# A change to a kernel

A Trainium2 kernel in raw Bass. Each change is traced through the code before it is run; then its result is given, and at the end why.

## The kernel

This version passes the check below. Parts that the changes do not touch are left out, as marked.

~~~python
import itertools
from contextlib import ExitStack
import concourse.bass as bass
from concourse import mybir
F32 = mybir.dt.float32
BF16 = mybir.dt.bfloat16
U8 = mybir.dt.uint8
I32 = mybir.dt.int32
U32 = mybir.dt.uint32
ALU = mybir.AluOpType
ACT = mybir.ActivationFunctionType
AX = mybir.AxisListType.X
P = 128
BANK = 512
RSQRT_SEED = 0x5F3759DF
NEWTON = 3
RSQRT_OPS = 3 + 3 * NEWTON
def attention_moe_kernel(nc, x, ctx, Wq, bq, Wk, bk, Wv, bv, Wo, bo, gamma, beta,
                         Wg, W1, W2, W3, Ws1, Ws2, Ws3, out):
    B, S, D = x.shape
    SK = ctx.shape[1]
    HD = Wq.shape[1]
    DH = 64
    NH = HD // DH
    E, _, H = W1.shape
    HS = Ws1.shape[1]
    TOPK = 4
    EPS_LN, EPS_ATT = 1e-5, 1e-3
    T = B * S
    KC = D // P
    HP = HD // P
    HK = NH * SK
    CK = (HK + P - 1) // P
    HKP = CK * P
    BK = B * SK
    HB = BANK // SK
    SB = -(-NH // HB)
    TG = 4
    GT = TG * P
    NT = T // P
    NG = NT // TG
    CAP = 4 * T * TOPK // E
    REG = CAP + P
    DUMMY = E * REG
# ... lines 45 to 57 left out
    EW = 3 * D
    EARLY = 5
# ... lines 60 to 63 left out
    xt = x.rearrange("b s d -> (b s) d")
# ... lines 65 to 69 left out
    with ExitStack() as stack:
        def sb(name, shape, dt=F32, scope=stack):
            return scope.enter_context(nc.sbuf_tensor(name, shape, dt))
        def sem(name):
            return stack.enter_context(nc.semaphore(name))
        big = sb("big", [P, E * EW])
        ew = big[:, :].rearrange("p (e n) -> p e n", e=E)
        a_at = EARLY * EW
        AVO = KC * HK + CK * D
        avo = big[:, a_at:a_at + B * AVO].rearrange("p (b n) -> p b n", b=B)
        A = avo[:, :, 0:KC * HK].rearrange("p b (k n) -> p k b n", k=KC)
# ... lines 81 to 87 stand in the diff
        onesb = sb("onesb", [P, P], BF16)
        iota_e = sb("iota_e", [P, E])
# ... lines 90 to 95 left out
        ln1 = sb("ln1", [P, NT, 2])
        ln1g = sb("ln1g", [P, 2, TG, 2])
# ... lines 98 to 100 left out
        gamma_b = sb("gamma_b", [P, D])
        beta_b = sb("beta_b", [P, D])
        zero = sb("zero", [P, D])
        filler = sb("filler", [P, ROW])
        dummy_rows = sb("dummy_rows", [P, ROW])
# ... lines 106 to 111 stand in the diff
        wk_sb = sb("wk_sb", [P, KC, HD], scope=p0)
        wv_sb = sb("wv_sb", [P, KC, HD], scope=p0)
        wo_sb = sb("wo_sb", [P, HP, D], scope=p0)
        NB = 3 * HP + KC
        bias_rows = sb("bias_rows", [NB, P], scope=p0)
# ... lines 117 to 120 left out
        wq_shift = sb("wq_shift", [P, HP], scope=p0)
        wqT = sb("wqT", [P, HP, D], scope=p0)
        kT = sb("kT", [P, HP, BK], scope=p0)
        vT = sb("vT", [P, HP, BK], scope=p0)
# ... lines 125 to 131 stand in the diff
        sm = sb("sm", [P, 2, HKP])
        pT = sb("pT", [P, 2, CK, P])
        as_k = "p t d -> p (t d)"
        xg_mid = [early[:, i, :, :].rearrange(as_k).rearrange("p (k n) -> p k n", k=KC) for i in range(2)]
# ... lines 136 to 143 left out
        upto = sb("upto", [P, E, E])
# ... lines 145 to 152 left out
        xnT = sb("xnT", [P, 2, KC, P], scope=p1)
        nmax = sb("nmax", [P, 2, NH], scope=p1)
        ssum = sb("ssum", [P, 2, NH], scope=p1)
        sinv = sb("sinv", [P, 2, NH], scope=p1)
# ... lines 157 to 198 left out
        base = sb("base", [P, NT, D])
# ... lines 200 to 212 left out
        def bank(i, n=1):
            return psum[:, i * BANK:(i + n) * BANK]
        scores_ps, pt_ps, o_ps, m_ps = bank(0, 3), bank(3, 3), bank(6), bank(7)
        def head_scores(h0, h1):
# ... lines 217 to 223 stand in the diff
            pt_psum pT_sbuf out_psum res_ready res_stats mv2_ready scaled_ready ln2_step xb_ready x2_ready
# ... lines 225 to 227 left out
            slot_e_ready picked_ready slotf_ready slot_ready pairs_e_ready rows_of_y_ready pair_ready weights_ready
            count_psum tab_step fill_ready tab_psum tab_ready
# ... lines 230 to 235 stand in the diff
        x2_stored = [sem(f"x2_stored{p}") for p in range(2)]
        ld_xg = [sem(f"ld_xg{p}") for p in range(2)]
        ld_x = [sem(f"ld_xblk{i}") for i in range(NX)]
        scattered = [sem(f"scattered{i}") for i in range(NX)]
        ld_x2g = [sem(f"ld_x2g{p}") for p in range(2)]
        base_stored = [sem(f"base_stored{p}") for p in range(2)]
        ld_xg_end = sem("ld_xg_end")
        ld_y = [sem(f"ld_y{p}") for p in range(RING)]
        stored = [sem(f"stored{p}") for p in range(RING)]
        def wait(eng, name, n):
            if not isinstance(n, int) or n > 0:
                eng.wait_ge(s[name] if isinstance(name, str) else name, n)
# ... lines 248 to 263 left out
        def num(j, p, t=None):
            return j * 2 + p if t is None else j * (2 * TG) + (p * TG + t)
        def wrap(n, size):
            return n % size
        def phase1(eng, step, first=1):
# ... lines 269 to 292 left out
        def packed_table(eng, name, row, n):
            assert n // PACK % 2 == 0
            regs = [eng.alloc_register(f"{name}{k}") for k in range(2)]
            def load_turn(i):
                values = {0: eng.snap(regs[0], min_val=0, max_val=2 ** 31 - 1)} if not isinstance(i, int) or i else {}
                def of_block(q):
                    w, byte = (q + PACK) // PACK, (q + PACK) % PACK
                    if w not in values:
                        eng.reg_load([regs[w % 2]], tabp[row:row + 1, bass.ds(i * (n // PACK) + w, 1)])
                        values[w] = eng.snap(regs[w % 2], min_val=0, max_val=2 ** 31 - 1)
# ... lines 303 to 310 stand in the diff
        products += [("a", d, 2 * j + i) for j in range(HP) for d in range(KC) for i in range(2)]
        for d in range(KC):
# ... lines 313 to 322 stand in the diff
                last = max((moved_by[e].index(q) for q in qs if mover[q] == e), default=None)
# ... lines 324 to 330 stand in the diff
            eng.wait_ge(s["p0_dve"], len(moved_by["dve"]))
        def phase1_over(eng):
# ... lines 333 to 337 left out
            eng.wait_ge(s["xnT_sbuf"], NT + 1)
        SP_FILLS, ACT_FILLS = 21, 26
        def fill_lists(eng, parts):
            regs = [eng.alloc_register(f"fill{parts[0][0]}_{k}") for k in range(max(e1 - e0 for e0, e1 in parts))]
            for e0, e1 in parts:
                eng.reg_load(regs[:e1 - e0], fill_at[0:1, e0:e1])
                for r in regs[:e1 - e0]:
                    at = eng.snap(r, min_val=0, max_val=DUMMY - P)
                    eng.dma_start(lists[bass.ds(at, P), :].rearrange("(a b) n -> a (b n)", a=16),
                                  lists[FILLER:FILLER + P, :].rearrange("(a b) n -> a (b n)", a=16)
                                  ).then_inc(s["filled"], 16)
# ... lines 349 to 355 left out
            return 4 if g < MID else 4 + 2 * (g % 2)
# ... lines 357 to 387 stand in the diff
                        at = (2 * k + i) * H
# ... lines 389 to 401 stand in the diff
                    load_x(jn, pn, t)
                if live(j, p):
                    sp.dma_start(y_d[bass.ds(num(j, p, t) * GT, GT), :].rearrange("(p r) d -> p r d", p=P),
                                 zero[:, :].unsqueeze(1).to_broadcast([P, TG, D])).then_inc(s["zeroed"], 16)
# ... lines 406 to 472 left out
            def load_turn(i):
# ... lines 474 to 477 left out
                for q in range(NX):
                    at = sp.snap(first_row[q], min_val=0, max_val=DUMMY)
# ... lines 480 to 519 left out
        def _(pool):
# ... lines 521 to 537 left out
            for rows_sb, at in ((filler, YPAIRS), (dummy_rows, YPAIRS + E * P)):
                pool.iota(rows_sb[:, Y_AT:W_AT], [[P, E]], base=at, channel_multiplier=1, **kw).then_inc(s["consts_raw"], 1)
            pool.affine_select(out=ident[:, :], in_=ident[:, :], compare_op=ALU.not_equal, fill=1.0, base=0,
                               pattern=[[-1, P]], channel_multiplier=1).then_inc(s["consts_raw"], 1)
            pool.affine_select(out=before[:, :], in_=before[:, :], compare_op=ALU.is_gt, fill=0.0, base=0,
# ... lines 543 to 554 stand in the diff
                    tt, k = i // TOPK, i % TOPK
                    pool.indirect_dma_start(
# ... lines 557 to 562 stand in the diff
                    wait(pool, "rows_of_y_ready", num(jh, ph) + 1)
# ... lines 564 to 566 left out
                if live(j, p):
                    wait(pool, "inverted", num(j, p, t) + 1)
                    e3 = sm[:, t % 2, 0:HK].rearrange("p (h k) -> p h k", h=NH)
                    pool.tensor_tensor(e3, e3, sinv[:, t % 2, :].unsqueeze(2).to_broadcast([P, NH, SK]), ALU.mult
                                       ).then_inc(s["probs_ready"], 1)
# ... lines 572 to 594 left out
        def p0_copy(eng, dst, src, bias=None):
# ... lines 596 to 602 left out
        def p0_move(e, q):
            src, kind = p0_bank(q), q[0]
            if kind == "bias":
                return p0_copy(e, biasT[:, :], src[:, 0:NB])
            if kind == "ctx":
                return p0_copy(e, ctxT[:, :, q[1] * SK:(q[1] + 1) * SK],
                               src[:, 0:KC * SK].rearrange("p (k n) -> p k n", k=KC))
            if kind == "wq":
                return nc.scalar.activation(wqT[:, q[1], :], src[:, 0:D], ACT.Copy, accum_out=wq_sum[:, q[1]:q[1] + 1])
            if kind == "k":
                return p0_copy(e, kT[:, q[1], :], src[:, 0:BK], biasT[:, HP + q[1]:HP + q[1] + 1])
            if kind == "v":
                return p0_copy(e, vT[:, q[1], :], src[:, 0:BK], biasT[:, 2 * HP + q[1]:2 * HP + q[1] + 1])
            if kind == "a":
                return p0_copy(e, A[:, q[1], :, q[2] * SK:(q[2] + 1) * SK],
                               src[:, 0:BK].rearrange("p (b n) -> p b n", b=B))
            if kind == "vo":
                return p0_copy(e, voT[:, :, q[2] * SK:(q[2] + 1) * SK],
                               src[:, 0:BK].rearrange("p (b n) -> p b n", b=B), bo_h[:, q[1]:q[1] + 1])
            if kind == "voT":
                _, d, b, c = q
                n = min(4, CK - c)
                return p0_copy(e, VO[:, b, c:c + n, d * P:(d + 1) * P],
                               src[:, 0:n * P].rearrange("p (c n) -> p c n", c=n))
# ... lines 627 to 639 stand in the diff
                wait(act, ld_xin[t], (num(j, p) + 1) * 16)
                nc.scalar.activation(xn[:, t, :], xin[:, t, :], ACT.Identity, scale=ln1g[:, p, t, 0:1],
                                     bias=ln1g[:, p, t, 1:2]).then_inc(s["xn_ready"], 1)
            def move_xnT(j, p, t):
                wait(act, "scores_psum", (num(j, p, t) - 1) * SB)
                wait(act, "xt_psum", num(j, p, t) + 1)
                nc.scalar.activation(xnT[:, t % 2, :, :].rearrange("p k n -> p (k n)"), pt_ps[:, HKP:HKP + D], ACT.Copy
                                     ).then_inc(s["xnT_sbuf"], 1)
            def move_xn2T(jh, ph, half, ps=m_ps):
                g = num(jh, ph)
                wait(act, "xn2T_stored", g * 16)
# ... lines 651 to 661 stand in the diff
                wait(act, "prefix_psum", g + 1)
# ... lines 663 to 673 left out
            def make_rows(jr, pr, tiles):
                for tt in tiles:
                    wait(act, lists_ready[pr], jr * (16 * TG * TOPK))
                    wait(act, "nmr3_ready", num(jr, pr) + 1)
# ... lines 678 to 688 stand in the diff
                                                bias=nmax[:, t % 2, h:h + 1], accum_out=ssum[:, t % 2, h:h + 1])
                    if h % HB == HB - 1 or h == NH - 1:
                        last.then_inc(s["exped"], 1)
            def move_pT(j, p, t):
                m = num(j, p, t)
                for c in range(0, CK, 4):
                    wait(act, "out_psum", m - 1)
                    wait(act, "pt_psum", m * 3 + (c // 4 + 1))
# ... lines 697 to 703 stand in the diff
                jx, px, tx = tile_ago(j, p, t, -2)
# ... lines 705 to 771 left out
        def rsqrt(dve, name, base, var, eps, w):
            def after(i):
                dve.wait_ge(s[name], base + i)
            nc.vector.tensor_scalar(w[:, 0, :], var, eps, None, ALU.add).then_inc(s[name], 1)
            after(1)
            nc.vector.tensor_scalar(w[:, 1, :].bitcast(I32), w[:, 0, :].bitcast(I32), 1, None, ALU.logical_shift_right
                                    ).then_inc(s[name], 1)
            after(2)
            nc.vector.tensor_scalar(w[:, 2, :].bitcast(I32), w[:, 1, :].bitcast(I32), -1.0, float(RSQRT_SEED),
                                    ALU.mult, ALU.add).then_inc(s[name], 1)
            for k in range(NEWTON):
                after(3 + 3 * k)
                nc.vector.tensor_tensor(w[:, 3, :], w[:, 2, :], w[:, 2, :], ALU.mult).then_inc(s[name], 1)
                after(4 + 3 * k)
                nc.vector.scalar_tensor_tensor(w[:, 1, :], w[:, 3, :], -0.5, w[:, 0, :], ALU.mult, ALU.mult
                                               ).then_inc(s[name], 1)
                after(5 + 3 * k)
                nc.vector.scalar_tensor_tensor(w[:, 2, :], w[:, 1, :], 1.5, w[:, 2, :], ALU.add, ALU.mult
                                               ).then_inc(s[name], 1)
# ... lines 791 to 799 stand in the diff
            def shift_wq():
                dve.wait_ge(s["p0_act"], moved_by["act"].index(("wq", HP - 1)) + 1)
                dve.wait_ge(s["bq_ready"], 1)
                nc.vector.scalar_tensor_tensor(wq_shift[:, :], wq_sum[:, :], -1.0 / D, bq_d[:, :], ALU.mult, ALU.add
                                               ).then_inc(s["wq_shift_ready"], 1)
                dve.wait_ge(s["wq_shift_ready"], 1)
                for j in range(HP):
# ... lines 807 to 820 stand in the diff
                        p0_moved(dve, ("bias",))
# ... lines 822 to 849 stand in the diff
            tops_due = counter(dve, "top_ready", 3 * TG, TG)
# ... lines 851 to 855 left out
            def second_center(jh, ph):
                g = num(jh, ph)
                for t in range(TG):
                    wait(dve, "mv2_ready", g * TG + (t + 1))
                    wait(dve, "x2_ready", (g - 1) * TG + (t + 1))
                    nc.vector.scalar_tensor_tensor(scaled[:, t, :], res[:, t, :], mv2[:, t, 0:1], gamma_b[:, :],
                                                   ALU.subtract, ALU.mult).then_inc(s["scaled_ready"], 1)
# ... lines 863 to 955 left out
            def place(jh, ph):
# ... lines 957 to 971 left out
                nc.vector.tensor_reduce(slotf[:, :, :], picked[:, :, :, :], AX, ALU.add).then_inc(s["slotf_ready"], 1)
                wait(dve, "slotf_ready", g + 1)
                nc.vector.tensor_scalar(slot[:, ph, :, :], slotf[:, :, :], trash_p[:, 0:1], None, ALU.add
# ... lines 975 to 994 stand in the diff
                if t == 1 and live(*ago(j, p, -1)) and live(j, p):
                    group_ln1(*ago(j, p, -1))
# ... lines 997 to 1007 left out
                jm, pm, tm = tile_ago(j, p, t, 2)
                if live(jm, pm):
# ... lines 1010 to 1015 left out
                    nc.vector.bn_stats(st2[:, tm, :], res[:, tm, :]).then_inc(s["res_stats"], 1)
                if t == 0 and live(*g2):
                    g = num(*g2)
                    wait(dve, "xn2T_stored", g * 16)
                    wait(dve, "xn2T_psum", g * 2 + 2)
# ... lines 1021 to 1029 stand in the diff
                    third_norm(*g1)
            phase1(dve, step, 2)
            drain(step, 0, 1)
            def shared_gate(g, c):
# ... lines 1034 to 1036 left out
                nc.vector.tensor_tensor(sh_out[:, c, :], sg_in[:, c, :], bank(2 + c), ALU.mult).then_inc(s["s_gated"], 1)
            def add_shared(g):
                wait(dve, ld_x2g[g % 2], 32 if g != 1 else 16)
                for half in range(2):
                    wait(dve, "z_psum", g * 2 + (half + 1))
                    to = x2g[g][:, 2 * half:2 * half + 2, :].rearrange("p t d -> p (t d)")
                    nc.vector.tensor_tensor(to, to, bank(4 + half), ALU.add).then_inc(s["z_added"], 1)
# ... lines 1044 to 1089 left out
            expert, first, at, row, row1, past_end, turn_e, turned = (tabw[:, i, :] for i in range(8))
# ... lines 1091 to 1125 left out
            def sum_group(g):
# ... lines 1127 to 1130 left out
                so_far, done = terms[0], sums_upto[g] - len(terms) + 1
# ... lines 1132 to 1166 left out
        def _(pe):
            mm = nc.tensor.matmul
            def transpose(out, in_):
                n = in_.shape[0]
                return nc.tensor.transpose(out, in_, ident[0:n, 0:n])
            def product(q):
                ps, kind = p0_bank(q), q[0]
                if kind == "bias":
                    pe.wait_ge(s["ld_bias"], 64)
                    return transpose(ps[:, 0:NB], bias_rows[:, :])
                if kind == "ctx":
                    pe.wait_ge(s["ld_ctx"], 16)
# ... lines 1179 to 1181 left out
                if kind == "wq":
                    pe.wait_ge(s["ld_wq"], 16)
                    for k in range(KC):
                        last = transpose(ps[:, k * P:(k + 1) * P], wq_sb[:, k, q[1] * P:(q[1] + 1) * P])
# ... lines 1186 to 1192 stand in the diff
                                  stop=k == KC - 1)
                    return last
                if kind == "a":
                    _, d, h = q
                    half = slice(h % 2 * DH, (h % 2 + 1) * DH)
# ... lines 1198 to 1201 left out
                if kind == "vo":
                    _, d, h = q
                    half = slice(h % 2 * DH, (h % 2 + 1) * DH)
                    pe.wait_ge(s["ld_wo"], 16)
# ... lines 1206 to 1210 left out
                p0_moved(pe, *[("vo", d, h) for h in range(NH)])
# ... lines 1212 to 1233 stand in the diff
                        last = transpose(ps[:, (k * 2 + tt) * P:(k * 2 + tt + 1) * P],
                                         rows[:, pr, half * 2 + tt, k * P:(k + 1) * P])
                last.then_inc(s["xn2T_psum"], 1)
            def make_logits(tt):
                for k in range(KC):
                    last = mm(m_ps[:, tt * E:(tt + 1) * E], xn2T[:, k, tt * P:(tt + 1) * P], wg[:, k, :],
                              start=k == 0, stop=k == KC - 1)
# ... lines 1241 to 1257 stand in the diff
                    wait(pe, "earlier_ready", num(j2, p2))
# ... lines 1259 to 1271 left out
                jm, pm, tm = tile_ago(j, p, t, 1)
                jn, pn, tn = tile_ago(j, p, t, -1)
                if live(jn, pn) and live(j, p):
                    wait(pe, "pT_sbuf", (n - 1) * 3)
                    transpose_x(jn, pn, tn).then_inc(s["xt_psum"], 1)
                jo, po, to = tile_ago(j, p, t, 2)
                if live(jo, po):
                    m = num(jo, po, to)
                    wait(pe, "res_ready", m)
                    for c in range(CK):
                        if c % 4 == 0:
                            wait(pe, "pT_sbuf", m * 3 + (c // 4 + 1))
                        last = mm(o_ps[:, 0:D], pT[:, to % 2, c, :], VO[:, bass.ds(batch(jo, po), 1), c, :],
                                  start=c == 0, stop=c == CK - 1)
                    last.then_inc(s["out_psum"], 1)
                if t == 0 and live(j2, p2):
                    wait(pe, "xn2T_sbuf", num(j2, p2) * 2 + 1)
# ... lines 1289 to 1302 stand in the diff
                        last = make_logits(tt)
# ... lines 1304 to 1306 left out
            pe.wait_ge(s["exped"], NT * SB)
            pe.wait_ge(s["pT_sbuf"], NT * 3)
            pe.wait_ge(s["xnT_sbuf"], NT + 1)
# ... lines 1310 to 1419 left out
def kernel(**inputs):
# ... lines 1421 to 1430 left out
    shape = inputs["x"].shape
# ... lines 1432 to 1435 left out
~~~

## The check

Each version is built for the chip and then run in the instruction-level simulator with its race detector on. The run must end, and the outputs must be finite and agree with the reference within bounds. A version can fail by a data race, a semaphore race, a deadlock, NaN or inf, wrong values, a read of memory that it has not written, or a refusal by the build. The simulator fills memory that was never written with NaN and refuses most reads of bytes that still belong to an earlier tile.

## Change 1, to the kernel above

~~~diff
--- before.py
+++ after.py
@@ -81,7 +81,7 @@
         VO = avo[:, :, KC * HK:AVO].rearrange("p b (c n) -> p b c n", c=CK)
         MIDDLE = (a_at + (B - 1) * AVO) // EW
         wq_sb = big[:, 0:KC * HD].rearrange("p (k n) -> p k n", k=KC)
-        xs = big[:, KC * HD:KC * HD + TG * D].rearrange("p (t d) -> p t d", t=TG)
+        xs = [big[:, KC * HD:KC * HD + TG * D].rearrange("p (t d) -> p t d", t=TG)]
         assert KC * HD + TG * D <= a_at and a_at + B * AVO <= E * EW
         ident = sb("ident", [P, P])
         before = sb("before", [P, P], BF16)
@@ -106,6 +106,8 @@
         pair = sb("pair", [P, TG, TOPK])
         before_sum = sb("before_sum", [P, 2, E], BF16)
         early = sb("early", [P, 3, TG, D])
+        xs += [early[:, i, :, :] for i in range(3)]
+        NXS = len(xs)
         p0 = ExitStack()
         ctx_sb = sb("ctx_sb", [SK, B, D], scope=p0)
         ctxT = sb("ctxT", [P, KC, BK], scope=p0)
@@ -125,7 +127,7 @@
         voT = sb("voT", [P, B, HKP], scope=p0)
         st1 = sb("st1", [P, NT, 6], scope=p0)
         mv1 = sb("mv1", [P, NT, 2], scope=p0)
-        nw1 = sb("nw1", [P, 4, NT], scope=p0)
+        nw1 = sb("nw1", [P, 2, 4, NT // 2], scope=p0)
         p0.close()
         xin = sb("xin", [P, TG, D])
         xn = sb("xn", [P, TG, D])
@@ -217,7 +219,7 @@
             at = h0 // HB * BANK + h0 % HB * SK
             return scores_ps[:, at:at + (h1 - h0) * SK]
         s = {n: sem(n) for n in """consts_raw consts upto_raw upto_ready
-            ld_ctx ld_bias ld_wq ld_wk ld_wv ld_wo ld_bc ld_small ld_xs weights ld_base zeroed filled dummy_filled
+            ld_ctx ld_bias ld_wq ld_wk ld_wk2 ld_wv ld_wo ld_bc ld_small weights ld_base zeroed filled dummy_filled
             p0_psum p0_act p0_dve bo_h_ready bq_ready voT_padded wq_shift_ready wq_shifted
             ln1_stats ln1_aggr ln1_step ln1_ready ln1g_ready pad_ready
             xn_ready xt_psum xnT_sbuf scores_psum nmax_ready exped inverted probs_ready
@@ -230,6 +232,7 @@
             s_psum s_silu s_gated z_psum z_added
             xbT_psum xbT_sbuf eh_psum eg_ready eh_ready ehT_psum ehT_sbuf yrow_ready eo_psum eo_ready
             ysum_step""".split()}
+        ld_xs = [sem(f"ld_xs{i}") for i in range(NXS)]
         ld_xin = [sem(f"ld_xin{t}") for t in range(TG)]
         ld_xres = [sem(f"ld_xres{p}") for p in range(2)]
         lists_ready = [sem(f"lists_ready{p}") for p in range(2)]
@@ -303,8 +306,8 @@
                     return ((values[w] >> (8 * byte)) & (E - 1)).with_bounds(min_val=0, max_val=E - 1)
                 return of_block
             return load_turn
-        products = [("bias",)]
-        products += [("ctx", b) for b in range(B)]
+        products = [("ctx", b) for b in range(B)]
+        products += [("bias",)]
         products += [("k", j) for j in range(HP)]
         products += [("wq", j) for j in range(HP)]
         products += [("v", j) for j in range(HP)]
@@ -313,10 +316,22 @@
             products += [("vo", d, h) for h in range(NH)]
             products += [("voT", d, b, c) for b in range(B) for c in range(0, CK, 4)]
         number = {q: i for i, q in enumerate(products)}
-        mover = {q: "dve" if i % 2 else "act" for i, q in enumerate(products)}
-        norm_at = ("vo", 1, 1)
-        mover.update({("vo", 1, h): "act" for h in range(2, 8)})
+        mover = {q: "act" if i % 2 else "dve" for i, q in enumerate(products)}
         mover.update({("wq", j): "act" for j in range(HP)})
+        firsts = [("vo", 0, 0), ("voT", 0, 0, 0), ("vo", 1, 0), ("voT", 1, 0, 0)]
+        begins = [number[q] for q in firsts] + [len(products)]
+        for part in (1, 3):
+            for i, q in enumerate(products[begins[part]:begins[part + 1]]):
+                mover[q] = "act" if i % 3 == 0 else "dve"
+        banks = {q: number[q] % 8 for q in products[:begins[0]]}
+        for i, q in enumerate(products[begins[0]:begins[1]]):
+            banks[q] = (3, 4, 6, 7, 0, 1, 2)[i % 7] if i < 7 else (3, 4, 6, 7)[(i - 7) % 4]
+        for i, q in enumerate(products[begins[1]:]):
+            banks[q] = (3, 4, 6, 7)[(i + 1) % 4]
+        held, bank_of = {}, {}
+        for q in products:
+            held[q] = bank_of.get(banks[q])
+            bank_of[banks[q]] = q
         moved_by = {e: [q for q in products if mover[q] == e] for e in ("act", "dve")}
         def p0_moved(eng, *qs):
             for e in ("act", "dve"):
@@ -324,7 +339,7 @@
                 if last is not None:
                     eng.wait_ge(s["p0_" + e], last + 1)
         def p0_bank(q):
-            return bank(number[q] % 8)
+            return bank(banks[q])
         def phase0_over(eng):
             eng.wait_ge(s["ln1_ready"], 1)
             eng.wait_ge(s["p0_act"], len(moved_by["act"]))
@@ -357,31 +372,38 @@
         block = stack.enter_context(nc.Block())
         @block.sync
         def _(sp):
+            def load_w(w_sb, w, name):
+                sp.dma_start(w_sb, w.rearrange("(k p) n -> p k n", p=P)).then_inc(s[name], 16)
+            def load_xs(g):
+                if g >= NXS:
+                    sp.wait_ge(s["ln1_stats"], (g - NXS + 1) * TG)
+                sp.dma_start(xs[g % NXS], xt[g * GT:(g + 1) * GT, :].rearrange("(t p) d -> p t d", p=P)
+                             ).then_inc(ld_xs[g % NXS], 16)
             sp.dma_start(ctx_sb[:, :, :], ctx.rearrange("b k d -> k b d")).then_inc(s["ld_ctx"], 16)
-            for i, v in enumerate((bq, bk, bv, bo)):
-                n = v.shape[0] // P
-                sp.dma_start(bias_rows[i * HP:i * HP + n, :], v.rearrange("(c p) -> c p", p=P)
-                             ).then_inc(s["ld_bias"], 16)
-            for w_sb, w, name in ((wk_sb[:, :, :], Wk, "ld_wk"), (wq_sb, Wq, "ld_wq"), (wv_sb[:, :, :], Wv, "ld_wv")):
-                sp.dma_start(w_sb, w.rearrange("(k p) n -> p k n", p=P)).then_inc(s[name], 16)
+            for half in range(2):
+                cols = slice(half * HD // 2, (half + 1) * HD // 2)
+                load_w(wk_sb[:, :, cols], Wk[:, cols], ("ld_wk", "ld_wk2")[half])
+            load_xs(0)
+            load_xs(1)
+            load_w(wq_sb, Wq, "ld_wq")
+            load_xs(2)
+            load_w(wv_sb[:, :, :], Wv, "ld_wv")
+            load_xs(3)
             sp.dma_start(wo_sb[:, :, :], Wo.rearrange("(c p) n -> p c n", p=P)).then_inc(s["ld_wo"], 16)
-            for t_sb, v in ((gamma_b, gamma), (beta_b, beta)):
-                sp.dma_start(t_sb[:, :], v.partition_broadcast(P)).then_inc(s["ld_bc"], 16)
-            for g in range(NG):
-                if g:
-                    sp.wait_ge(s["ln1_stats"], g * TG)
-                sp.dma_start(xs, xt[g * GT:(g + 1) * GT, :].rearrange("(t p) d -> p t d", p=P)
-                             ).then_inc(s["ld_xs"], 16)
+            def load_x(j, p, t):
+                sp.dma_start(xin[:, t, :], xt[bass.ds(wrap(num(j, p, t), NT) * P, P), :]).then_inc(ld_xin[t], 16)
+            sp.wait_ge(s["p0_psum"], number[("ctx", B - 1)] + 1)
+            for t in range(TG):
+                load_x(0, 0, t)
+            for g in range(NXS, NG):
+                load_xs(g)
             sp.dma_start(wg[:, :, :], Wg.rearrange("(k p) n -> p k n", p=P)).then_inc(s["ld_small"], 16)
             for i, w in enumerate((Ws1, Ws3)):
                 sp.dma_start(ws13[:, :, i * HS:(i + 1) * HS], w.rearrange("(k p) n -> p k n", p=P)
                              ).then_inc(s["ld_small"], 16)
             sp.dma_start(ws2[:, :, :], Ws2.rearrange("(k p) n -> p k n", p=P)).then_inc(s["ld_small"], 16)
-            def load_x(j, p, t):
-                sp.dma_start(xin[:, t, :], xt[bass.ds(wrap(num(j, p, t), NT) * P, P), :]).then_inc(ld_xin[t], 16)
-            sp.wait_ge(s["p0_psum"], number[("ctx", B - 1)] + 1)
-            for t in range(TG):
-                load_x(0, 0, t)
+            for t_sb, v in ((gamma_b, gamma), (beta_b, beta)):
+                sp.dma_start(t_sb[:, :], v.partition_broadcast(P)).then_inc(s["ld_bc"], 16)
             def load_experts(e0, e1, name):
                 for k in range(KC):
                     for i, w in enumerate((W1, W3)):
@@ -389,13 +411,15 @@
                         sp.dma_start(ew[:, e0:e1, at:at + H], w[e0:e1, k * P:(k + 1) * P, :].rearrange("e p n -> p e n")
                                      ).then_inc(s[name], 16)
                 sp.dma_start(ew[:, e0:e1, 2 * D:3 * D], W2[e0:e1].rearrange("e p n -> p e n")).then_inc(s[name], 16)
-            sp.wait_ge(s["ln1_ready"], 1)
-            load_experts(0, EARLY, "weights")
             sp.wait_ge(s["consts"], 1)
             sp.dma_start(lists[DUMMY:DUMMY + P, :], dummy_rows[:, :]).then_inc(s["dummy_filled"], 16)
             sp.dma_start(lists[FILLER:FILLER + P, :], filler[:, :]).then_inc(s["dummy_filled"], 16)
-            phase0_over(sp)
             def step(j, p, t):
+                if isinstance(j, int) and num(j, p, t) == 2:
+                    phase0_over(sp)
+                if isinstance(j, int) and num(j, p, t) == TG:
+                    sp.wait_ge(s["ln1_ready"], 2)
+                    load_experts(0, EARLY, "weights")
                 jn, pn = ago(j, p, -1)
                 if live(j, p):
                     wait(sp, "xn_ready", num(j, p, t) + 1)
@@ -543,12 +567,13 @@
                                pattern=[[1, P]], channel_multiplier=-1).then_inc(s["consts_raw"], 1)
             pool.wait_ge(s["consts_raw"], len(raw) + 4)
             pool.memset(zero[:, :], 0.0).then_inc(s["consts"], 1)
-            phase0_over(pool)
-            pool.memset(upto[:, :, :], 1.0).then_inc(s["upto_raw"], 1)
-            pool.wait_ge(s["upto_raw"], 1)
-            pool.affine_select(out=upto[:, :, :], in_=upto[:, :, :], compare_op=ALU.is_ge, fill=0.0, base=0,
-                               pattern=[[1, E], [-1, E]], channel_multiplier=0).then_inc(s["upto_ready"], 1)
-            pool.wait_ge(s["ld_bc"], 32)
+            def mark_upto():
+                phase0_over(pool)
+                pool.memset(upto[:, :, :], 1.0).then_inc(s["upto_raw"], 1)
+                pool.wait_ge(s["upto_raw"], 1)
+                pool.affine_select(out=upto[:, :, :], in_=upto[:, :, :], compare_op=ALU.is_ge, fill=0.0, base=0,
+                                   pattern=[[1, E], [-1, E]], channel_multiplier=0).then_inc(s["upto_ready"], 1)
+                pool.wait_ge(s["ld_bc"], 32)
             slots_due = counter(pool, "slot_ready", 2, 1)
             def scatter_rows(jh, ph, first, last):
                 for i in range(first, last):
@@ -557,6 +582,8 @@
                         out=lists, out_offset=bass.IndirectOffsetOnAxis(ap=slot[:, ph, tt, k:k + 1], axis=0),
                         in_=rows[:, ph, tt, :], in_offset=None).then_inc(lists_ready[ph], 16)
             def step(j, p, t):
+                if isinstance(j, int) and num(j, p, t) == TG:
+                    mark_upto()
                 jh, ph = ago(j, p, 3)
                 if t == 0 and live(jh, ph):
                     wait(pool, "rows_ready", (num(jh, ph) + 1) * TG)
@@ -627,13 +654,10 @@
             raise AssertionError(q)
         @block.scalar
         def _(act):
-            for q in moved_by["act"]:
-                act.wait_ge(s["p0_psum"], number[q] + 1)
-                if q[0] in ("k", "v"):
-                    p0_moved(act, ("bias",))
-                if q[0] == "vo":
-                    act.wait_ge(s["bo_h_ready"], 1)
-                p0_move("act", q).then_inc(s["p0_act"], 1)
+            for i, v in enumerate((bq, bk, bv, bo)):
+                n = v.shape[0] // P
+                act.dma_start(bias_rows[i * HP:i * HP + n, :], v.rearrange("(c p) -> c p", p=P)
+                              ).then_inc(s["ld_bias"], 16)
             def norm_x(j, p, t):
                 wait(act, "ln1g_ready", num(j, p) + 1)
                 wait(act, "res_ready", num(j, p, t) + (1 - TG))
@@ -651,11 +675,6 @@
                 wait(act, "xn2T_psum", g * 2 + (half + 1))
                 nc.scalar.activation(xn2T[:, :, half * 2 * P:(half + 1) * 2 * P],
                                      ps.rearrange("p (k n) -> p k n", k=KC), ACT.Copy).then_inc(s["xn2T_sbuf"], 1)
-            act.wait_ge(s["p0_psum"], number[("v", HP - 1)] + 1)
-            norm_x(0, 0, 0)
-            norm_x(0, 0, 1)
-            phase0_over(act)
-            move_xnT(0, 0, 0)
             def take_pos(jr, pr):
                 g = num(jr, pr)
                 wait(act, "slot_e_ready", g)
@@ -678,11 +697,11 @@
                     nc.scalar.activation(rows[:, pr, tt, 0:D], x2[:, pr, tt, :], ACT.Identity,
                                          scale=nw3[:, 2, tt:tt + 1], bias=nmr3[:, tt:tt + 1]
                                          ).then_inc(s["rows_ready"], 1)
-            def exp_scores(j, p, t):
+            def exp_scores(j, p, t, first=0, last_h=NH):
                 n = num(j, p, t)
                 wait(act, "inverted", n - 1)
                 wait(act, "pt_psum", (n - 1) * 3)
-                for h in range(NH):
+                for h in range(first, last_h):
                     if h % HB == 0:
                         wait(act, "nmax_ready", n * 2 + (1 if h < 2 * HB else 2))
                     last = nc.scalar.activation(sm[:, t % 2, h * SK:(h + 1) * SK], head_scores(h, h + 1), ACT.Exp,
@@ -697,7 +716,36 @@
                     k = min(4, CK - c)
                     nc.scalar.activation(pT[:, t % 2, c:c + k, :].rearrange("p c n -> p (c n)"),
                                          pt_ps[:, c * P:(c + k) * P], ACT.Copy).then_inc(s["pT_sbuf"], 1)
+            norm_at, first_xT_at = [q for q in moved_by["act"] if q[0] == "a"][12], [q for q in moved_by["act"] if q[:2] == ("vo", 0)][1]
+            exps_at = [[q for q in moved_by["act"] if q[:2] == ("voT", d)][1:] for d in range(KC)]
+            more_at = [q for q in moved_by["act"] if q[:2] == ("vo", 1)][2]
+            assert [len(e) for e in exps_at] == [SB, SB]
+            for q in moved_by["act"]:
+                act.wait_ge(s["p0_psum"], number[q] + 1)
+                if q[0] in ("k", "v"):
+                    p0_moved(act, ("bias",))
+                if q[0] == "vo":
+                    act.wait_ge(s["bo_h_ready"], 1)
+                p0_move("act", q).then_inc(s["p0_act"], 1)
+                if q == norm_at:
+                    norm_x(0, 0, 0)
+                    norm_x(0, 0, 1)
+                if q == first_xT_at:
+                    move_xnT(0, 0, 0)
+                for t, at in enumerate(exps_at):
+                    if q in at:
+                        c = at.index(q)
+                        if c == 0:
+                            move_xnT(0, 0, t + 1)
+                        exp_scores(0, 0, t, c * HB, min((c + 1) * HB, NH))
+                if q == more_at:
+                    norm_x(0, 0, 2)
+            move_pT(0, 0, 0)
+            norm_x(0, 0, 3)
+            phase0_over(act)
             def step(j, p, t):
+                if isinstance(j, int) and 0 <= num(j, p, t) < 2:
+                    return
                 g1, g2 = ago(j, p, 1), ago(j, p, 2)
                 jn, pn, tn = tile_ago(j, p, t, -1)
                 jm, pm, tm = tile_ago(j, p, t, 1)
@@ -791,9 +839,9 @@
         @block.vector
         def _(dve):
             def stats1(g):
-                dve.wait_ge(s["ld_xs"], 16 * (g + 1))
+                dve.wait_ge(ld_xs[g % NXS], 16 * (g // NXS + 1))
                 for t in range(g * TG, (g + 1) * TG):
-                    nc.vector.bn_stats(st1[:, t, :], xs[:, t % TG, :]).then_inc(s["ln1_stats"], 1)
+                    nc.vector.bn_stats(st1[:, t, :], xs[g % NXS][:, t % TG, :]).then_inc(s["ln1_stats"], 1)
                 for t in range(g * TG, (g + 1) * TG):
                     dve.wait_ge(s["ln1_stats"], t + 1)
                     nc.vector.bn_aggr(mv1[:, t, :], st1[:, t, :]).then_inc(s["ln1_aggr"], 1)
@@ -807,14 +855,55 @@
                     nc.vector.tensor_scalar(wqT[:, j, :], wqT[:, j, :], wq_shift[:, j:j + 1], None, ALU.add
                                             ).then_inc(s["wq_shifted"], 1)
             nc.vector.memset(voT[:, :, HK:HKP], 0.0).then_inc(s["voT_padded"], 1)
-            stats_at = [("v", 0), ("v", 5), ("a", 1, 1), ("a", 1, 6), ("a", 1, 11), ("vo", 0, 0), ("vo", 0, 10), ("voT", 0, 3, 4)]
+            def norm1(half):
+                n0 = half * NT // 2
+                mean, var = mv1[:, n0:n0 + NT // 2, 0], mv1[:, n0:n0 + NT // 2, 1]
+                of_half, w = ln1[:, n0:n0 + NT // 2, :], nw1[:, half, :, :]
+                done = half * (RSQRT_OPS + 2)
+                dve.wait_ge(s["ln1_aggr"], n0 + NT // 2)
+                rsqrt(dve, "ln1_step", done, var, EPS_LN, w)
+                dve.wait_ge(s["ln1_step"], done + RSQRT_OPS)
+                nc.vector.tensor_copy(of_half[:, :, 0], w[:, 2, :]).then_inc(s["ln1_step"], 1)
+                dve.wait_ge(s["ln1_step"], done + RSQRT_OPS + 1)
+                nc.vector.scalar_tensor_tensor(w[:, 3, :], mean, -1.0, w[:, 2, :], ALU.mult, ALU.mult
+                                               ).then_inc(s["ln1_step"], 1)
+                dve.wait_ge(s["ln1_step"], done + RSQRT_OPS + 2)
+                nc.vector.tensor_scalar(of_half[:, :, 1], w[:, 3, :], 1.0, None, ALU.add).then_inc(s["ln1_ready"], 1)
+            def group_ln1(j, p):
+                wait(dve, "xn_ready", (num(j, p) - 1) * TG)
+                if isinstance(j, int):
+                    wait(dve, "ln1_ready", 2 if num(j, p) >= NG // 2 else 1)
+                nc.vector.tensor_scalar(ln1g[:, p, :, :], ln1[:, bass.ds(wrap(num(j, p), NG) * TG, TG), :], 1.0, None, ALU.mult
+                                        ).then_inc(s["ln1g_ready"], 1)
+            def maxima(j, p, t):
+                n = num(j, p, t)
+                wait(dve, "exped", (n - 1) * SB)
+                for i, (h0, h1) in enumerate(((0, 2 * HB), (2 * HB, NH))):
+                    wait(dve, "scores_psum", n * SB + 2 + i)
+                    sc = (scores_ps[:, 0:2 * BANK].rearrange("p (b n) -> p b n", b=2)[:, :, 0:HB * SK]
+                          .rearrange("p b (h k) -> p b h k", h=HB) if i == 0 else
+                          head_scores(h0, h1).rearrange("p (h k) -> p h k", h=h1 - h0))
+                    mx = nmax[:, t % 2, h0:h1]
+                    nc.vector.tensor_reduce(mx.rearrange("p (b h) -> p b h", b=2) if i == 0 else mx, sc, AX, ALU.max,
+                                            negate=True).then_inc(s["nmax_ready"], 1)
+            def invert(j, p, t):
+                n = num(j, p, t)
+                wait(dve, "probs_ready", n - 1)
+                wait(dve, "exped", (n + 1) * SB)
+                nc.vector.reciprocal(sinv[:, t % 2, :], ssum[:, t % 2, :]).then_inc(s["inverted"], 1)
+            stats_at = [("k", 1), ("k", 3), ("k", 5), ("wq", 0)]
+            invert_at = [q for q in moved_by["dve"] if q[:2] == ("vo", 1)][-2]
             for q in products:
-                if q[0] == "ctx" and q[1] == B - 1:
+                if q == ("k", 1):
                     p0_moved(dve, ("bias",))
                     nc.vector.tensor_scalar(bq_d[:, :], biasT[:, 0:HP], 1.0 / D, None, ALU.mult
                                             ).then_inc(s["bq_ready"], 1)
                     nc.vector.tensor_scalar(bo_h[:, :], biasT[:, 3 * HP:NB], 1.0 / NH, None, ALU.mult
                                             ).then_inc(s["bo_h_ready"], 1)
+                if q == firsts[1]:
+                    maxima(0, 0, 0)
+                if q == firsts[3]:
+                    maxima(0, 0, 1)
                 if mover[q] == "dve":
                     dve.wait_ge(s["p0_psum"], number[q] + 1)
                     if q[0] in ("k", "v"):
@@ -822,28 +911,21 @@
                     if q[0] == "vo":
                         dve.wait_ge(s["bo_h_ready"], 1)
                     p0_move("dve", q).then_inc(s["p0_dve"], 1)
+                if q == invert_at:
+                    invert(0, 0, 0)
+                if q in stats_at:
+                    stats1(stats_at.index(q))
                 if q == ("v", 3):
                     shift_wq()
-                if q in stats_at:
-                    stats1(stats_at.index(q))
-                if q == norm_at:
-                    dve.wait_ge(s["ln1_aggr"], NT)
-                    rsqrt(dve, "ln1_step", 0, mv1[:, :, 1], EPS_LN, nw1)
-                    dve.wait_ge(s["ln1_step"], RSQRT_OPS)
-                    nc.vector.tensor_copy(ln1[:, :, 0], nw1[:, 2, :]).then_inc(s["ln1_step"], 1)
-                    dve.wait_ge(s["ln1_step"], RSQRT_OPS + 1)
-                    nc.vector.scalar_tensor_tensor(nw1[:, 3, :], mv1[:, :, 0], -1.0, nw1[:, 2, :], ALU.mult, ALU.mult
-                                                   ).then_inc(s["ln1_step"], 1)
-                    dve.wait_ge(s["ln1_step"], RSQRT_OPS + 2)
-                    nc.vector.tensor_scalar(ln1[:, :, 1], nw1[:, 3, :], 1.0, None, ALU.add).then_inc(s["ln1_ready"], 1)
-            def group_ln1(j, p):
-                wait(dve, "xn_ready", (num(j, p) - 1) * TG)
-                nc.vector.tensor_scalar(ln1g[:, p, :, :], ln1[:, bass.ds(wrap(num(j, p), NG) * TG, TG), :], 1.0, None, ALU.mult
-                                        ).then_inc(s["ln1g_ready"], 1)
-            dve.wait_ge(s["ln1_ready"], 1)
-            group_ln1(0, 0)
+                if q == ("wq", 1):
+                    norm1(0)
+                    group_ln1(0, 0)
+                if q == ("v", HP - 1):
+                    dve.wait_ge(s["p0_psum"], number[q] + 1)
+                    nc.vector.memset(sm[:, :, HK:HKP], 0.0).then_inc(s["pad_ready"], 1)
+            group_ln1(0, 1)
+            invert(0, 0, 1)
             phase0_over(dve)
-            nc.vector.memset(sm[:, :, HK:HKP], 0.0).then_inc(s["pad_ready"], 1)
             res_stats_due = counter(dve, "res_stats", 4 * TG, TG)
             x2_stats_due = counter(dve, "x2_stats", 4 * TG, TG)
             probs_due = counter(dve, "prob_ready", 3, 1)
@@ -975,20 +1057,18 @@
                                         ).then_inc(s["slot_ready"], 1)
             def step(j, p, t):
                 n = num(j, p, t)
-                heads = "p (h k) -> p h k"
                 g1, g2, g3 = (ago(j, p, d) for d in (1, 2, 3))
+                if isinstance(j, int) and 0 <= n < 2:
+                    return
                 if t == 1 and live(*g2):
                     shift_logits(*g2)
                 if live(j, p):
-                    wait(dve, "exped", (n - 1) * SB)
-                    for i, (h0, h1) in enumerate(((0, 2 * HB), (2 * HB, NH))):
-                        wait(dve, "scores_psum", n * SB + 2 + i)
-                        sc = (scores_ps[:, 0:2 * BANK].rearrange("p (b n) -> p b n", b=2)[:, :, 0:HB * SK]
-                              .rearrange("p b (h k) -> p b h k", h=HB) if i == 0 else
-                              head_scores(h0, h1).rearrange(heads, h=h1 - h0))
-                        mx = nmax[:, t % 2, h0:h1]
-                        nc.vector.tensor_reduce(mx.rearrange("p (b h) -> p b h", b=2) if i == 0 else mx, sc, AX, ALU.max,
-                                                negate=True).then_inc(s["nmax_ready"], 1)
+                    maxima(j, p, t)
+                if isinstance(j, int) and num(j, p) == 0:
+                    stats1(NXS + 2 * (t - 2))
+                    stats1(NXS + 2 * (t - 2) + 1)
+                if isinstance(j, int) and n == TG:
+                    norm1(1)
                 if t == 0 and live(*g3):
                     label_rows(*g3)
                     place(*g3)
@@ -1021,9 +1101,7 @@
                     nc.vector.tensor_copy(xn2T[:, :, 2 * P:4 * P], m_ps.rearrange("p (k n) -> p k n", k=KC)
                                           ).then_inc(s["xn2T_sbuf"], 1)
                 if live(j, p):
-                    wait(dve, "probs_ready", n - 1)
-                    wait(dve, "exped", (n + 1) * SB)
-                    nc.vector.reciprocal(sinv[:, t % 2, :], ssum[:, t % 2, :]).then_inc(s["inverted"], 1)
+                    invert(j, p, t)
                 if t == 1 and live(*g1):
                     second_norm(*g1)
                 if t == 2 and live(*g1):
@@ -1186,7 +1264,7 @@
                     return last
                 if kind in "kv":
                     w_sb = wk_sb if kind == "k" else wv_sb
-                    pe.wait_ge(s["ld_w" + kind], 16)
+                    pe.wait_ge(s["ld_wk2" if kind == "k" and q[1] >= HP // 2 else "ld_w" + kind], 16)
                     p0_moved(pe, *[("ctx", b) for b in range(B)])
                     for k in range(KC):
                         last = mm(ps[:, 0:BK], w_sb[:, k, q[1] * P:(q[1] + 1) * P], ctxT[:, k, :], start=k == 0,
@@ -1212,22 +1290,53 @@
                 for i in range(min(4, CK - c)):
                     last = transpose(ps[:, i * P:(i + 1) * P], voT[:, b, (c + i) * P:(c + i + 1) * P])
                 return last
-            pe.wait_ge(s["consts"], 1)
-            for i, q in enumerate(products):
-                if i >= 8:
-                    p0_moved(pe, products[i - 8])
-                product(q).then_inc(s["p0_psum"], 1)
-            phase0_over(pe)
-            pe.wait_ge(s["pad_ready"], 1)
-            pe.wait_ge(s["ld_small"], 64)
             def transpose_x(j, p, t):
                 wait(pe, "xn_ready", num(j, p, t) + 1)
                 for k in range(KC):
                     last = transpose(pt_ps[:, HKP + k * P:HKP + (k + 1) * P], xn[:, t, k * P:(k + 1) * P])
                 return last
-            transpose_x(0, 0, 0).then_inc(s["xt_psum"], 1)
             def batch(j, p):
                 return j
+            def make_scores(j, p, t):
+                n, b = num(j, p, t), batch(j, p)
+                wait(pe, "xnT_sbuf", n + 1)
+                for c in range(SB):
+                    h0, h1 = c * HB, min((c + 1) * HB, NH)
+                    cols = slice(h0 * SK, h1 * SK)
+                    wait(pe, "exped", (n - 1) * SB + (c + 1))
+                    for k in range(KC):
+                        last = mm(head_scores(h0, h1), xnT[:, t % 2, k, :], A[:, k, bass.ds(b, 1), cols],
+                                  start=k == 0, stop=k == KC - 1)
+                    last.then_inc(s["scores_psum"], 1)
+            def transpose_probs(j, p, t):
+                m = num(j, p, t)
+                wait(pe, "pT_sbuf", m * 3)
+                wait(pe, "xnT_sbuf", min(m + 3, NT + 1) if isinstance(m, int) else m + 3)
+                wait(pe, "probs_ready", m + 1)
+                for c in range(CK):
+                    last = transpose(pt_ps[:, c * P:(c + 1) * P], sm[:, t % 2, c * P:(c + 1) * P])
+                    if c % 4 == 3 or c == CK - 1:
+                        last.then_inc(s["pt_psum"], 1)
+            pe.wait_ge(s["consts"], 1)
+            for q in products:
+                if q == firsts[0]:
+                    p0_moved(pe, *[r for r in products[:begins[0]] if banks[r] == 5])
+                    transpose_x(0, 0, 0).then_inc(s["xt_psum"], 1)
+                if q == firsts[1]:
+                    p0_moved(pe, *[r for r in products[:begins[1]] if r[0] == "a" or banks[r] < SB])
+                    make_scores(0, 0, 0)
+                    transpose_x(0, 0, 1).then_inc(s["xt_psum"], 1)
+                if q == firsts[3]:
+                    make_scores(0, 0, 1)
+                    wait(pe, "xnT_sbuf", 2)
+                    transpose_x(0, 0, 2).then_inc(s["xt_psum"], 1)
+                if held[q] is not None:
+                    p0_moved(pe, held[q])
+                product(q).then_inc(s["p0_psum"], 1)
+            phase0_over(pe)
+            pe.wait_ge(s["pad_ready"], 1)
+            pe.wait_ge(s["ld_small"], 64)
+            transpose_probs(0, 0, 0)
             def transpose_rows(jr, pr, half, ps=m_ps):
                 for tt in range(2):
                     for k in range(KC):
@@ -1241,17 +1350,10 @@
                 return last
             def step(j, p, t):
                 n = num(j, p, t)
-                b = batch(j, p)
+                if isinstance(j, int) and 0 <= n < 2:
+                    return
                 if live(j, p):
-                    wait(pe, "xnT_sbuf", n + 1)
-                    for c in range(SB):
-                        h0, h1 = c * HB, min((c + 1) * HB, NH)
-                        cols = slice(h0 * SK, h1 * SK)
-                        wait(pe, "exped", (n - 1) * SB + (c + 1))
-                        for k in range(KC):
-                            last = mm(head_scores(h0, h1), xnT[:, t % 2, k, :], A[:, k, bass.ds(b, 1), cols],
-                                      start=k == 0, stop=k == KC - 1)
-                        last.then_inc(s["scores_psum"], 1)
+                    make_scores(j, p, t)
                 jh, ph = ago(j, p, 1)
                 j2, p2 = ago(j, p, 2)
                 if t == 2 and live(j2, p2):
@@ -1289,14 +1391,7 @@
                     wait(pe, "rows_ready", num(j2, p2) * TG + 4)
                     transpose_rows(j2, p2, 1)
                 if live(jm, pm):
-                    m = num(jm, pm, tm)
-                    wait(pe, "pT_sbuf", m * 3)
-                    wait(pe, "xnT_sbuf", min(m + 3, NT + 1) if isinstance(m, int) else m + 3)
-                    wait(pe, "probs_ready", m + 1)
-                    for c in range(CK):
-                        last = transpose(pt_ps[:, c * P:(c + 1) * P], sm[:, tm % 2, c * P:(c + 1) * P])
-                        if c % 4 == 3 or c == CK - 1:
-                            last.then_inc(s["pt_psum"], 1)
+                    transpose_probs(jm, pm, tm)
                 if t == 0 and live(j2, p2):
                     wait(pe, "xn2T_sbuf", num(j2, p2) * 2 + 2)
                     for tt in range(TG):
~~~

### Trace

1. Hunks in order.
- `xs` becomes a list: one slice of `big` plus three of `early`. `nw1` is split into halves of `[P, 2, 4, NT // 2]`.
- Semaphores: `ld_wk2` is added, and `ld_xs` becomes four.
- `products` puts ctx before bias. `mover` is rewritten, and `banks` and `held` are new tables.
- SP: loads are reordered, Wk is halved, `phase0_over(sp)` moves to tile 2, and the expert load moves to tile 4.
- Pool: `mark_upto` moves to tile 4.
- ACT: it issues the bias DMAs, and its phase 0 loop also runs norms, `move_xnT`, the exps of tiles 0 and 1, and `move_pT(0,0,0)`.
- DVE: halved `norm1`, `maxima` and `invert` inside phase 0, and statistics of groups 4 to 7 in steps 2 and 3.
- PE: scores, x transposes and the first probability transpose move into or next to phase 0. Steps 0 and 1 return.

2. Sizes. `assert [len(e) for e in exps_at] == [SB, SB]` gives KC = 2, so D = 256. The old `stats_at` has eight entries, so NG = 8, NT = 32 and B = 4. Old `("a", 1, 11)` needs NH >= 12. Does `[12]` in `norm_at` overrun? With HP = 6 there are 24 "a" products, 12 of them on ACT, and the index would fail. The shape is not printed. HP = 8, NH = 16 with SK near 77 also fits every printed constant: HB = 6, SB = 3, HK = 1232, CK = 10 and HKP = 1280, with three `pT_sbuf` increments. HP = 6 is not forced, so no refusal follows. HP = 8 is used below.

3. Numbers: ctx 0-3, bias 4, k 5-12, wq 13-20, v 21-28, a 29-60, vo0 61-76, voT0 77-88, vo1 89-104, voT1 105-116. voT0 has 12 items, and `i % 3 == 0` gives ACT items 0, 3, 6, 9. `[1:]` leaves three, so the assertion holds. ACT holds 16 of the "a" items, so index 12 exists.

4. PSUM banks. `transpose_x` writes `pt_ps[:, 1280:1536]`, the upper half of bank 5. From number 61 on, `banks` uses 3, 4, 6, 7, with 0, 1, 2 once each in vo0. Does tile 0's transpose meet a bank 5 reader? `p0_moved(pe, *[... banks[r] == 5])` stands before it. Scores use banks 0-2, after `r[0] == "a" or banks[r] < SB` has been moved; this covers A as well. Each later p0 product waits for `held[q]`. For the second x transpose, `make_scores(0,0,0)` has already waited for `xnT_sbuf` >= 1; the third has `wait(pe, "xnT_sbuf", 2)`. `transpose_probs(0,0,0)` writes banks 3-5 after `phase0_over(pe)` and `xnT_sbuf` >= 3. No bank has two unordered users here.

5. Deadlock, by walking the chain. DVE runs `stats1(0..3)` up to ("wq", 0), then `norm1(0)` and `group_ln1(0, 0)`. ACT at `norm_at` gets `ln1g_ready` 1 and raises `xn_ready` to 2. PE at 61 transposes. ACT at its second vo0 item moves `xnT` (1). PE at 77 scores tile 0, giving `scores_psum` 3, and transposes tile 1. DVE `maxima` takes 2 then 3 and gives `nmax_ready` 2. ACT at voT0 item 3 takes `xt_psum` 2, then exps; items 6 and 9 bring `exped` to 3. DVE `invert(0,0,0)` in vo1 needs 3. ACT's third vo1 item raises `xn_ready` to 3. PE at 105 scores tile 1 (`exped` 1, 2, 3; `xnT_sbuf` 2) and transposes tile 2. ACT moves `xnT` (3) and exps tile 1. No wait precedes its producer.

6. The end of phase 0. ACT `move_pT(0,0,0)` waits for `pt_psum` 1..3. PE gives those after `phase0_over(pe)`, for which ACT's p0 moves are already done, and after `probs_ready` 1. Pool's step 0 no longer stands behind `phase0_over`, so it only needs `inverted` 1. This closes without a cycle.

7. Skipped steps. Originally steps 0 and 1 gave exps 0 and 1, `move_xnT` 1 and 2, `norm_x` 2 and 3, `move_pT` 0, `maxima` and `invert` 0 and 1, and `group_ln1(0,1)`. Each now appears exactly once. PE step 2 then does scores 2, x transpose 3 (needing `pT_sbuf` 3 and `xn_ready` 4), probs 1 and output 0. The counts agree.

8. x statistics. `load_xs(4)` waits for `ln1_stats` 4, and `load_xs(7)` for 16, the end of `stats1(3)` in phase 0. `stats1(4)` waits for 32 on its own semaphore. Steps 2 and 3 run groups 4, 5 and 6, 7. `norm1(1)` starts at base `RSQRT_OPS + 2` = 14, which matches 12 + 2 increments. Experts overwrite `xs[0]` only after `ln1_ready` 2. Can SP block the chain at tile 4? DVE's `maxima` for tile 4 needs xin tile 4, loaded at SP step 0. It cannot.

9. Reused memory: the buffers after `p0.close()` lie over the p0 ones. In words, ctx_sb is 0-1024, ctxT ends at 1640, wk at 3688, wv at 5736 and wo at 7784. `xin` covers ctx_sb only, and its loads wait for the last ctx product. `xn` covers ctxT and wk; `norm_at` is past all v products. `sm` is 2048-4608, over wk and wv; the pad memset waits for the last v product's `p0_psum`. `pT` is 4608-7168, over wv and wo; it is written after `phase0_over(pe)`. All of these are ordered.

10. `xnT`, `nmax`, `ssum` and `sinv` come after `upto`, at word 8192 or later if E = 32, and are now written during vo and voT. Over wqT or kT that would be safe, since the "a" products are finished. Over vT or voT it would race. The left-out allocations decide. Likewise `st1`, `mv1` and `nw1` stay live until step 4. Nothing printed places a conflicting writer.

11. `gamma_b`: `ld_bc` is now waited for by Pool at tile 4. Does DVE read gamma earlier? `second_norm` comes at t = 1 of the next group, and `second_center` needs its `mv2_ready`. The call of `second_center` is left out; if it stands at tile 6, `maxima` there waits for `scores_psum` 20, which PE raises after it has passed `probs_ready` 5 in `transpose_probs`, and that follows Pool's wait. Plausible and not contradicted.

12. Remaining places. Each half of k waits for its own semaphore. For `bq_d`, bias is number 4, which DVE has moved before ("k", 1). `group_ln1` waits for `ln1_ready` 2 from group 4 on, for constant j. SP steps 0 and 1 write `y_d` from `zero` after `consts`. The norm operands are per-partition slices and legal. The Trainium skill says a same-engine read after write on VectorE needs a semaphore; `norm1` keeps `ln1_step` waits between its operations.

13. Weighing: no printed line gives a certain fault. The riskiest new access is the early write of tile data over p0 memory. For `sm` it is closed by `dve.wait_ge(s["p0_psum"], number[q] + 1)`. For `xnT` and the late `st1` the addresses are unseen, so a data race is the leading alternative. The forecast is a pass.

Verdict before the run: it passes the check (chance of passing: 66 in 100).

### Result

The version passed the check. It also gave the right result on a Trainium2 chip.

## Why change 1 passed

A near version failed with a semaphore race:

~~~text
SemaphoreRace: PE (I-6476) waits for semaphore $107 ld_wk >= 16, which can be met by SP (I-53) (incremented it to 16) and also by SP (I-54) (incremented it to 32): on hardware the wait may pass after either.
~~~

From that version to this one (the hunks that bear on the fault; 3 others are left out):

~~~diff
--- before.py
+++ after.py
@@ -220,5 +220,5 @@
             return scores_ps[:, at:at + (h1 - h0) * SK]
         s = {n: sem(n) for n in """consts_raw consts upto_raw upto_ready
-            ld_ctx ld_bias ld_wq ld_wk ld_wv ld_wo ld_bc ld_small ld_xs weights ld_base zeroed filled dummy_filled
+            ld_ctx ld_bias ld_wq ld_wk ld_wk2 ld_wv ld_wo ld_bc ld_small weights ld_base zeroed filled dummy_filled
             p0_psum p0_act p0_dve bo_h_ready bq_ready voT_padded wq_shift_ready wq_shifted
             ln1_stats ln1_aggr ln1_step ln1_ready ln1g_ready pad_ready
@@ -378,9 +379,9 @@
                     sp.wait_ge(s["ln1_stats"], (g - NXS + 1) * TG)
                 sp.dma_start(xs[g % NXS], xt[g * GT:(g + 1) * GT, :].rearrange("(t p) d -> p t d", p=P)
-                             ).then_inc(s["ld_xs"], 16)
+                             ).then_inc(ld_xs[g % NXS], 16)
             sp.dma_start(ctx_sb[:, :, :], ctx.rearrange("b k d -> k b d")).then_inc(s["ld_ctx"], 16)
             for half in range(2):
                 cols = slice(half * HD // 2, (half + 1) * HD // 2)
-                load_w(wk_sb[:, :, cols], Wk[:, cols], "ld_wk")
+                load_w(wk_sb[:, :, cols], Wk[:, cols], ("ld_wk", "ld_wk2")[half])
             load_xs(0)
             load_xs(1)
@@ -1264,5 +1265,5 @@
                 if kind in "kv":
                     w_sb = wk_sb if kind == "k" else wv_sb
-                    pe.wait_ge(s["ld_w" + kind], 32 if kind == "k" and q[1] >= HP // 2 else 16)
+                    pe.wait_ge(s["ld_wk2" if kind == "k" and q[1] >= HP // 2 else "ld_w" + kind], 16)
                     p0_moved(pe, *[("ctx", b) for b in range(B)])
                     for k in range(KC):
~~~

The easiest place to break was the split of the Wk load. SP now issues two DMAs, `load_w(wk_sb[:, :, cols], Wk[:, cols], ("ld_wk", "ld_wk2")[half])`, with no wait between them. Each half has its own semaphore, and PE waits for 16 on the one matching `q[1] >= HP // 2`. So 16 can only mean that the needed half has landed.

The near version sent both halves to `"ld_wk"`, and PE waited for 16 or 32. Its run reported that I-6476's wait for `ld_wk >= 16` can be met by I-53 and also by I-54. The lines that bear on this message are the name list, the `load_w` call and the PE wait. The hunks shown also move the `xs` loads from one shared `ld_xs` to one semaphore per slot, a like sharing that this message does not name.

The rule comes from the message and from the Trainium skill's page on DMA: up to 16 engines finish independently, so two DMAs in flight on one semaphore can fill the count before the first has landed, and each in-flight slot that is waited for separately needs its own semaphore. By that page the near version could read stale Wk on a chip (no chip run of it is shown). The kernel before the change had one Wk DMA on `ld_wk`, so only that DMA could meet its wait.

The rest holds in part because `held[q]`, `p0_moved` and waits such as those on `xnT_sbuf`, `exped` and `nmax_ready` order the new early PSUM users, and each skipped step's increments reappear in phase 0 or directly after it.

The trace in hindsight. Recounted, one detail is false: step 1 puts `move_pT(0,0,0)` in ACT's phase 0 loop, but the call stands after that loop, at the end of phase 0 where step 6 treats it, so nothing later depends on the slip. Step 12 holds the deciding fact in one line, "Each half of k waits for its own semaphore", without saying why one shared semaphore would fail. Step 8 likewise notes that `stats1(4)` waits for 32 on its own semaphore. Steps 4 to 7 close the real risks of the move: banks, wait order and counts.

Step 2's shape (HP 8, SK near 77) is a fit, and steps 3, 4, 5 and 9 rest on it. Step 10 rests on left-out allocations and an assumed E of 32; step 11 on the left-out call of `second_center`. The pass shows no race found by the simulator over those addresses, and the chip's right result agrees; neither prints the shapes.

To carry over. When one load is split into several DMAs issued without a wait between them, check that each part a consumer waits for separately has its own semaphore, since a partial count on a shared one does not tell which DMA has landed.
